# Deeper input ring for the first node phase, index-building transfers moved to the ScalarE queue, and the first residual added on VectorE

A Trainium2 kernel in raw Bass, reviewed for correctness before it was run.

## The reference

~~~python
import numpy as np
import jax
import jax.numpy as jnp
def _softmax(x, axis=-1):
    return jax.nn.softmax(x, axis=axis)
def _gelu(x):
    return jax.nn.gelu(x, approximate=True)
def _silu(x):
    return jax.nn.silu(x)
def _sigmoid(x):
    return jax.nn.sigmoid(x)
def _layernorm(x, axis=-1, eps=1e-05):
    m = jnp.mean(x, axis=axis, keepdims=True)
    v = jnp.var(x, axis=axis, keepdims=True)
    return (x - m) / jnp.sqrt(v + eps)
def _scatter_add(tgt, idx, src, axis=0):
    return tgt.at[idx].add(src)
def _segment_sum(src, seg, n):
    return jax.ops.segment_sum(src, seg, n)
kernel_name = 'mk_gnn_resnorm_d2_gnn_r16_177302'
def setup_inputs(seed: int=0):
    np.random.seed(seed)
    _w = jnp.asarray
    def _rec_inputs():
        import jax
        import jax.numpy as jnp
        _gk = jax.random.key(seed)
        x = -0.0001126 + 1 * jax.random.normal(jax.random.fold_in(_gk, 1), (6250, 256), jnp.float32)
        src = jax.random.randint(jax.random.fold_in(_gk, 2), (100000,), 0, 6250, jnp.int32)
        dst = jax.random.randint(jax.random.fold_in(_gk, 3), (100000,), 0, 6250, jnp.int32)
        _o = jnp.argsort(dst, stable=True)
        src = src[_o]
        dst = dst[_o]
        return (x, src, dst)
    x, src, dst = _rec_inputs()
    def _L0_gnn_setup():
        import jax, jax.numpy as jnp
        import numpy as np
        H, C = (4, 64)
        NEG_SLOPE = 0.2
        def _gatv2_layer(x, src, dst, n, Wl, Wr, att, b):
            xl = (x @ Wl).reshape(n, H, C)
            xr = (x @ Wr).reshape(n, H, C)
            e = jax.nn.leaky_relu(xl[src] + xr[dst], NEG_SLOPE)
            logits = jnp.einsum('ehc,hc->eh', e, att)
            m = jax.ops.segment_max(logits, dst, num_segments=n)
            ex = jnp.exp(logits - m[dst])
            denom = jax.ops.segment_sum(ex, dst, num_segments=n)
            alpha = ex / (denom[dst] + 1e-16)
            msg = xl[src] * alpha[:, :, None]
            out = jax.ops.segment_sum(msg, dst, num_segments=n)
            return out.reshape(n, H * C) + b
        key = jax.random.key(seed)
        ks = jax.random.split(key, 10)
        N, E, F = (1875, 30000, 256)
        x = jax.random.normal(ks[0], (N, F), dtype=jnp.float32)
        edge_index = jax.random.randint(ks[1], (2, E), 0, N, dtype=jnp.int64)
        s = 1.0 / np.sqrt(F)
        def w(k, shape):
            return jax.random.uniform(k, shape, jnp.float32, -s, s)
        return {'x': x, 'edge_index': edge_index, 'Wl1': w(ks[2], (F, H * C)), 'Wr1': w(ks[3], (F, H * C)), 'att1': w(ks[4], (H, C)), 'b1': jnp.zeros((H * C,), jnp.float32), 'Wl2': w(ks[5], (F, H * C)), 'Wr2': w(ks[6], (F, H * C)), 'att2': w(ks[7], (H, C)), 'b2': jnp.zeros((H * C,), jnp.float32)}
    _L0_gnn_all = _L0_gnn_setup()
    _L0_gnn_in = {k: v for k, v in _L0_gnn_all.items() if k in ('Wl1', 'Wr1', 'att1', 'b1', 'Wl2', 'Wr2', 'att2', 'b2')}
    del _L0_gnn_all
    def _L1_gnn_setup():
        import jax, jax.numpy as jnp
        import numpy as np
        ALPHA = 0.2
        N_NODES, N_EDGES, N_FEAT, N_HID, N_HEADS = (3125, 50000, 256, 32, 8)
        key = jax.random.key(seed)
        k_h, k_w, k_a, k_s, k_d = jax.random.split(key, 5)
        h = jax.random.normal(k_h, (N_NODES, N_FEAT), dtype=jnp.float32)
        W = jax.random.normal(k_w, (N_HEADS, N_FEAT, N_HID), dtype=jnp.float32) * 0.05
        a = jax.random.normal(k_a, (N_HEADS, 2 * N_HID), dtype=jnp.float32) * 0.05
        src = jax.random.randint(k_s, (N_EDGES,), 0, N_NODES, dtype=jnp.int32)
        dst = jax.random.randint(k_d, (N_EDGES,), 0, N_NODES, dtype=jnp.int32)
        return {'h': h, 'W': W, 'a': a, 'src': src, 'dst': dst}
    _L1_gnn_all = _L1_gnn_setup()
    _L1_gnn_in = {k: v for k, v in _L1_gnn_all.items() if k in ('W', 'a')}
    del _L1_gnn_all
    return {'x': x, 'src': src, 'dst': dst, 'L0_gnn_Wl1': _L0_gnn_in['Wl1'], 'L0_gnn_Wr1': _L0_gnn_in['Wr1'], 'L0_gnn_att1': _L0_gnn_in['att1'], 'L0_gnn_b1': _L0_gnn_in['b1'], 'L0_gnn_Wl2': _L0_gnn_in['Wl2'], 'L0_gnn_Wr2': _L0_gnn_in['Wr2'], 'L0_gnn_att2': _L0_gnn_in['att2'], 'L0_gnn_b2': _L0_gnn_in['b2'], 'L1_gnn_W': _L1_gnn_in['W'], 'L1_gnn_a': _L1_gnn_in['a']}
def reference(x, src, dst, L0_gnn_Wl1, L0_gnn_Wr1, L0_gnn_att1, L0_gnn_b1, L0_gnn_Wl2, L0_gnn_Wr2, L0_gnn_att2, L0_gnn_b2, L1_gnn_W, L1_gnn_a):
    import jax
    import jax.numpy as jnp
    def _L0_gnn_ref(x, edge_index, Wl1, Wr1, att1, b1, Wl2, Wr2, att2, b2):
        import jax, jax.numpy as jnp
        import numpy as np
        H, C = (4, 64)
        NEG_SLOPE = 0.2
        def _gatv2_layer(x, src, dst, n, Wl, Wr, att, b):
            xl = (x @ Wl).reshape(n, H, C)
            xr = (x @ Wr).reshape(n, H, C)
            e = jax.nn.leaky_relu(xl[src] + xr[dst], NEG_SLOPE)
            logits = jnp.einsum('ehc,hc->eh', e, att)
            m = jax.ops.segment_max(logits, dst, num_segments=n)
            ex = jnp.exp(logits - m[dst])
            denom = jax.ops.segment_sum(ex, dst, num_segments=n)
            alpha = ex / (denom[dst] + 1e-16)
            msg = xl[src] * alpha[:, :, None]
            out = jax.ops.segment_sum(msg, dst, num_segments=n)
            return out.reshape(n, H * C) + b
        n = x.shape[0]
        loops = jnp.arange(n, dtype=edge_index.dtype)
        src = jnp.concatenate([edge_index[0], loops])
        dst = jnp.concatenate([edge_index[1], loops])
        h = _gatv2_layer(x, src, dst, n, Wl1, Wr1, att1, b1)
        h = jax.nn.elu(h)
        h = _gatv2_layer(h, src, dst, n, Wl2, Wr2, att2, b2)
        return h
    def _L1_gnn_ref(h, W, a, src, dst):
        import jax, jax.numpy as jnp
        import numpy as np
        ALPHA = 0.2
        N_NODES, N_EDGES, N_FEAT, N_HID, N_HEADS = (3125, 50000, 256, 32, 8)
        N = h.shape[0]
        H, _, D = W.shape
        Wh = jnp.einsum('nf,hfd->hnd', h, W)
        a1, a2 = (a[:, :D], a[:, D:])
        s1 = jnp.einsum('hnd,hd->hn', Wh, a1)
        s2 = jnp.einsum('hnd,hd->hn', Wh, a2)
        e = jax.nn.leaky_relu(s1[:, src] + s2[:, dst], ALPHA)
        seg_max = jax.vmap(lambda x: jax.ops.segment_max(x, dst, num_segments=N))(e)
        ex = jnp.exp(e - seg_max[:, dst])
        denom = jax.vmap(lambda x: jax.ops.segment_sum(x, dst, num_segments=N))(ex)
        attn = ex / denom[:, dst]
        msg = attn[:, :, None] * Wh[:, src]
        out = jax.vmap(lambda m: jax.ops.segment_sum(m, dst, num_segments=N))(msg)
        return jnp.transpose(out, (1, 0, 2)).reshape(N, H * D)
    edge_index = jnp.stack([src, dst])
    x = _layernorm(x + _L0_gnn_ref(x, edge_index, L0_gnn_Wl1, L0_gnn_Wr1, L0_gnn_att1, L0_gnn_b1, L0_gnn_Wl2, L0_gnn_Wr2, L0_gnn_att2, L0_gnn_b2), axis=-1)
    x = _layernorm(x + _L1_gnn_ref(x, L1_gnn_W, L1_gnn_a, src, dst), axis=-1)
    return x
_drawn_inputs = setup_inputs
def setup_inputs(seed=0):
    import zlib
    import numpy as np
    out = dict(_drawn_inputs(seed))
    spreads = {'L0_gnn_b1': (0.0, 0.1), 'L0_gnn_b2': (0.0, 0.1)}
    factors = {'L0_gnn_Wr1': 36.158, 'L0_gnn_att1': 8.0, 'L0_gnn_Wr2': 64.0, 'L0_gnn_att2': 64.0}
    for name, (base, spread) in spreads.items():
        noise = np.random.default_rng([zlib.crc32(name.encode()), seed]).standard_normal(out[name].shape)
        drawn = base * np.exp(spread * noise) if base else spread * noise
        out[name] = jnp.asarray(drawn.astype(out[name].dtype))
    for name, factor in factors.items():
        out[name] = (out[name] * factor).astype(out[name].dtype)
    return out
~~~

## The kernel before

This version passed the check below.

Parts that the change does not touch are left out, as marked.

~~~python
from contextlib import ExitStack
import concourse.bass as bass
from concourse import mybir
P = 128
GI = 16
Q = 4
K4 = GI // Q
ATT0 = K4 - 1
D = 256
ROW = D + 8
WIN = 9 * GI - 1
BIG = 1e30
SLOPE = 0.2
EPS = 1e-5
ALU = mybir.AluOpType
ACT = mybir.ActivationFunctionType
AX = mybir.AxisListType
F32 = mybir.dt.float32
BF16 = mybir.dt.bfloat16
I32 = mybir.dt.int32
DVE = mybir.EngineType.DVE
PE = mybir.EngineType.PE
# ... lines 23 to 31 left out
def gnn_program(nc, x, src, dst, wl1, wr1, att1, b1, wl2, wr2, att2, b2, w_gat, a_gat, out):
    N = out.shape[0]
    CHUNKS = dst.shape[0]
    TILES = x.shape[0] // P
    ITEMS = CHUNKS + TILES - 1
    NG = ITEMS // GI
    NB, BS = cut(ITEMS)
    CB, CS = cut(CHUNKS)
    assert NG % 2 == 0 and NG >= 4 and N % P and TILES >= 4
    FB = 4
    LAST = N - (TILES - 1) * P
    tab = [nc.dram_tensor(f"table{l}", (TILES * P, ROW), F32, kind="Internal").ap() for l in range(3)]
    hx_dram = nc.dram_tensor("hx_dram", (TILES * P, D), F32, kind="Internal").ap()
    idx_dram = nc.dram_tensor("idx_dram", (NG, P, GI), I32, kind="Internal").ap()
    rel_dram = nc.dram_tensor("rel_dram", (ITEMS, P), BF16, kind="Internal").ap()
    key_dram = nc.dram_tensor("key_dram", (ITEMS * P + 2,), F32, kind="Internal").ap()
    flag_dram = nc.dram_tensor("flag_dram", (ITEMS, 4 * P), F32, kind="Internal").ap()
    with ExitStack() as ctx:
        def sb(name, shape, dt=F32):
            return ctx.enter_context(nc.sbuf_tensor(name, shape, dt))
        def psum(name, shape):
            return ctx.enter_context(nc.psum_tensor(name, shape, F32))
        def sem(name):
            return ctx.enter_context(nc.semaphore(name))
# ... lines 56 to 60 left out
        G = sb("gathered", [P, 2, GI, ROW])
# ... lines 62 to 72 left out
        DT = sb("DT", [P, 2, GI * P], BF16)
# ... lines 74 to 108 left out
        W = sb("W", [P, 2, 544])
# ... lines 110 to 149 left out
        key = carve(NB * P)[0:BS].rearrange("p (b e) -> p b e", b=NB)
        prev = carve(NB * P)[0:BS].rearrange("p (b e) -> p b e", b=NB)
        nxt = carve(NB * P)[0:BS].rearrange("p (b e) -> p b e", b=NB)
        flg = carve(NB * 4 * P)[0:BS].rearrange("p (b f e) -> p b f e", b=NB, f=4)
        relbf = carve(NB * P // 2).bitcast(BF16)[0:BS].rearrange("p (b e) -> p b e", b=NB)
        srcf, lastf = prev, dstf
        KI = max(ITEMS, P)
        assert KI <= 8 * P
        iota_k_i = flags[:].rearrange("p b f e -> p (b f e)")[:, 0:KI].bitcast(I32)
        kbig = carve(KI)
        cols = carve(16 * 8)
        cmp = x3[:].rearrange("p t s r -> p (t s r)") if CB * ITEMS <= TILES * 3 * D else sb("cmp", [P, CB * ITEMS], BF16)[:]
        cmp = cmp[0:CS, 0:CB * ITEMS].rearrange("p (j k) -> p j k", j=CB)
        kf = carve(16)
        ki = carve(48).bitcast(I32).rearrange("p (a c) -> p a c", a=3)
        pre_ld = sem("pre_ld")
        pre_iota = sem("pre_iota")
        pre_ones = sem("pre_ones")
        pre_v = sem("pre_v")
        pre_pe = sem("pre_pe")
        pre_act = sem("pre_act")
        pre_gather = sem("pre_gather")
        pre_rel = sem("pre_rel")
        pre_key = sem("pre_key")
        pre_shift = sem("pre_shift")
        pre_flag = sem("pre_flag")
        pre_idx = sem("pre_idx")
        pre_acc = sem("pre_acc")
        w_in = sem("w_in")
        att_in = sem("att_in")
        w_ready = sem("w_ready")
        w_step = sem("w_step")
        h_in = [sem(f"h_in{b}") for b in range(2)]
        own_in = [sem(f"own_in{b}") for b in range(4)]
        res_in = [sem(f"res_in{b}") for b in range(4)]
        res8_in = [sem(f"res8_in{b}") for b in range(8)]
        h_ready = sem("h_ready")
        h_turned = sem("h_turned")
        ht_ready = sem("ht_ready")
        mm_done = sem("mm_done")
        xls_ready = sem("xls_ready")
        xr_ready = sem("xr_ready")
        self_ready = sem("self_ready")
        split_done = sem("split_done")
        rest_done = sem("rest_done")
        middle_done = sem("middle_done")
        s3_zero = sem("s3_zero")
        s3_step = sem("s3_step")
        p0_ready = sem("p0_ready")
        p1_ready = sem("p1_ready")
        sub1_done = sem("sub1_done")
        sub2_done = sem("sub2_done")
        self_z = sem("self_z")
        sum_ready = sem("sum_ready")
        merge_in = sem("merge_in")
        merge_exp = sem("merge_exp")
        node_step = sem("node_step")
        stat_step = sem("stat_step")
        mean_ready = sem("mean_ready")
        rstd_step = sem("rstd_step")
        elu_step = sem("elu_step")
        o_ready = sem("o_ready")
        self_step = sem("self_step")
        den_step = sem("den_step")
        acc_zero = sem("acc_zero")
        elu_exp = sem("elu_exp")
        var_ready = sem("var_ready")
        std_ready = sem("std_ready")
        acc_read = sem("acc_read")
        stored = [sem(f"stored{b}") for b in range(2)]
        hx_stored = [sem(f"hx_stored{b}") for b in range(4)]
# ... lines 221 to 260 left out
        def tally():
            seen = []
            def of(signal):
                return next((c for c in seen if c[0] is signal), None)
            def up(signal, n=1):
# ... lines 266 to 301 left out
        HALF = [(TILES + 1) // 2, TILES // 2]
        QUARTER = [(TILES + 3 - b) // 4 for b in range(4)]
        def tiles(eng, *parts, ring=2, apart=0):
            deepest = max(lag for _, lag in parts)
            def step(j, bit):
# ... lines 307 to 347 left out
        def _(sp):
# ... lines 349 to 369 left out
                                         a_gat[:, s * 32:(s + 1) * 32].partition_broadcast(P)).then_inc(w_in, 16)
                    if l > 0:
                        sp.dma_start(bias[:], (b1, b2)[l - 1].partition_broadcast(P)).then_inc(w_in, 16)
            def attention_blocks(l):
                att = (att1, att2)[l]
                with nc.allow_non_contiguous_dma(reason="256 attention weights as columns"):
                    for h in range(4):
                        r, q = h % 2, h // 2
                        sp.dma_start(attpad[r * 64:(r + 1) * 64, q, ATT0 + K4 * h:ATT0 + 1 + K4 * h],
                                     att[h:h + 1, :].rearrange("o c -> c o")).then_inc(att_in, 16)
            def rows(t):
                return bass.ds(t * P, P)
            def node_loads(l, *more):
                ring = 4 if l > 1 else 2
                def load(t, b, h):
                    if not (static(t) and t < ring):
                        if l == 0:
                            sp.wait_ge(h_turned, t - 1)
                        elif l == 1:
                            sp.wait_ge(acc_read, t - 1)
                        elif l == 2:
                            sp.wait_ge(acc_read, t + ((l - 1) * TILES - 3))
                    if l == 0:
                        sp.dma_start(hbuf[:, b, :], x[rows(t), :]).then_inc(h_in[b], 16)
                    if l in (1, 2):
                        sp.dma_start(own[:, b, :], tab[l - 1][rows(t), :]).then_inc(own_in[b], 16)
                    if l == 2:
                        if not (static(t) and t < ring):
                            sp.wait_ge(sum_ready, t - 3)
                        sp.dma_start(res[:, b, :], x[rows(t), :]).then_inc(res_in[b], 16)
                    if l == 3:
                        if not (static(t) and t < 8):
                            sp.wait_ge(sum_ready, t + (TILES - 7))
                        sp.dma_start(res8[:, b, :], hx_dram[rows(t), :]).then_inc(res8_in[b], 16)
                def store(t, b, h):
                    T = t + l * TILES
                    if l == 3:
                        sp.wait_ge(h_ready, t + (2 * TILES + 1))
                        if static(t) and t == TILES - 1:
                            sp.dma_start(out[t * P:N, :], hbuf[0:LAST, b % 4, :]).then_inc(out_stored[b % 4], 16)
                        else:
                            sp.dma_start(out[rows(t), :], hbuf[:, b % 4, :]).then_inc(out_stored[b % 4], 16)
                        return
                    sp.wait_ge(xls_ready, T + 1)
                    sp.dma_start(tab[l][rows(t), :], xls[:, b % 2, :]).then_inc(stored[b % 2], 16)
                def keep(t, b, h):
                    sp.wait_ge(h_ready, t + (TILES + 1))
                    sp.dma_start(hx_dram[rows(t), :], hbuf[:, b, :]).then_inc(hx_stored[b], 16)
                if l == 2:
                    tiles(sp, (load, 0), (store, 8), (keep, 6), ring=4)
                elif l == 3:
                    tiles(sp, (load, 0), (store, 11), ring=8)
                else:
                    tiles(sp, (load, 0), (store, 4 + l), *more, apart=APART if l == 0 else 0)
                if l == 3:
                    for b in range(4):
                        sp.wait_ge(out_stored[b], 16 * QUARTER[b])
            def group_loads(l):
                H = heads(l)
                def body(gh, b):
                    G1 = gh * 2 + (b + l * NG)
                    k0 = (gh * 2 + b) * GI
                    if not (static(G1) and G1 < 2):
                        sp.wait_ge(dt_free, 1)
                        take(sp, (dt_free, 1))
                    sp.dma_start(idx[:, b, :], idx_dram[bass.ds(gh * 2 + b, 1)].rearrange("o p i -> p (o i)")).then_inc(idx_in[b], 16)
                    sp.dma_start(DT[:, b, :], rel_dram[bass.ds(k0, GI), :].rearrange("k e -> (k e)").partition_broadcast(P)).then_inc(relb_in[b], 16)
                    if not (static(G1) and G1 < 2):
                        sp.wait_ge(flags_free, 1)
                        take(sp, (flags_free, 1))
                    if l == 2:
                        sp.dma_start(flags[:, b].rearrange("p f e -> p (f e)"),
                                     flag_dram[bass.ds(k0, GI), :].unsqueeze(0).to_broadcast([H, GI, 4 * P])).then_inc(flags_in[b], 16)
                    else:
                        of_group = flag_dram[bass.ds(k0, GI), :].rearrange("(k a) f -> a k f", a=Q)
                        for a in range(Q):
                            sp.dma_start(flags[a * (P // Q):a * (P // Q) + H * K4, b].rearrange("p f e -> p (f e)"),
                                         of_group[a].unsqueeze(0).to_broadcast([H, K4, 4 * P])).then_inc(flags_in[b], 16)
                    with nc.allow_non_contiguous_dma(reason="one flag of each chunk, for each head"):
                        for r, (f, e) in enumerate(((2, P - 1), (3, 0))):
                            of = flag_dram[bass.ds(k0, GI), f * P + e:f * P + e + 1].rearrange("k o -> o k")
                            sp.dma_start(spans[0:1, b, r, 1 - r:GI + 1 - r], of).then_inc(spans_in[b], 16)
                body(0, 0)
                body(0, 1)
                if l < 2:
                    weights(l + 1)
                sp.addr_align(256, max_nops=0)
                with sp.Fori(1, NG // 2) as j:
                    body(j, 0)
                    body(j, 1)
            weights(0)
            sp.wait_ge(pre_ones, 1)
            attention_blocks(0)
            def indices(t, b, h):
                if static(t) and t == REL_STORED:
                    sp.wait_ge(pre_v, PV_REL)
                    sp.dma_start(rel_dram.rearrange("(b p) e -> p b e", p=BS), relbf).then_inc(pre_rel, 16)
                    flat = key_dram[1:1 + ITEMS * P].rearrange("(b p e) -> p b e", p=BS, e=P)
                    sp.dma_start(flat, key).then_inc(pre_key, 16)
                    sp.dma_start(key_dram[0:1], zeros[0:1, 0:1]).then_inc(pre_key, 16)
                    sp.dma_start(key_dram[1 + ITEMS * P:2 + ITEMS * P], zeros[0:1, 0:1]).then_inc(pre_key, 16)
                if static(t) and t == SHIFTED:
                    sp.wait_ge(pre_key, 48)
                    sp.wait_ge(pre_act, 3)
                    sp.dma_start(prev, key_dram[0:ITEMS * P].rearrange("(b p e) -> p b e", p=BS, e=P)).then_inc(pre_shift, 16)
                    sp.dma_start(nxt, key_dram[2:2 + ITEMS * P].rearrange("(b p e) -> p b e", p=BS, e=P)).then_inc(pre_shift, 16)
                    sp.dma_start(idx_dram.rearrange("g p i -> p g i"), src_items.rearrange("p (g i) -> p g i", i=GI)).then_inc(pre_idx, 16)
                if static(t) and t == FLAGS_STORED:
                    sp.wait_ge(pre_v, PV_FLAG)
                    sp.dma_start(flag_dram.rearrange("(b p) f -> p b f", p=BS), flg.rearrange("p b f e -> p b (f e)")).then_inc(pre_flag, 16)
            node_loads(0, (indices, 0))
            sp.wait_ge(pre_rel, 16)
            sp.wait_ge(pre_flag, 16)
            sp.wait_ge(pre_idx, 16)
            for l in range(3):
                group_loads(l)
                if l < 2:
                    sp.wait_ge(edge_done, l + 1)
                if l == 0:
                    attention_blocks(1)
                if l == 2:
                    sp.wait_ge(edge_done, 3)
                    for b in range(4):
                        sp.wait_ge(hx_stored[b], 16 * QUARTER[b])
                node_loads(l + 1)
        @block.gpsimd
        def _(pool):
            nc.gpsimd.memset(ones_b[:], 1.0)
            nc.gpsimd.memset(zeros[:], 0.0)
            nc.gpsimd.memset(eps_col[:], EPS)
            nc.gpsimd.memset(xls[:], 0.0)
# ... lines 501 to 503 left out
            nc.gpsimd.iota(ki[:, 2, 0:NB], [[BS, NB]], base=0, channel_multiplier=1).then_inc(pre_iota, 1)
            pool.wait_ge(pre_v, PV_COL)
            for b in range(NB):
                for to, frm in ((g_dst, dst), (g_src, src)):
# ... lines 508 to 512 left out
            def node_pool(l):
                def clear(t, b, h):
                    if not (static(t) and t == 0 and l == 1):
                        pool.wait_ge(acc_zero, t + (l - 1) * TILES)
                    pool.wait_ge(acc_read, t + ((l - 1) * TILES + 1))
                    carry_wait(1)
                    if l == 2:
                        nc.gpsimd.tensor_copy(s3[:, bass.ds(t, 1), :, :].rearrange("p o s c -> p (o s c)"),
                                              zeros[:, 0:1].to_broadcast([P, 3 * WIN])).then_inc(s3_zero, 1)
                    nc.gpsimd.tensor_copy(acc[:, bass.ds(t, 1), :].rearrange("p o r -> p (o r)"),
                                          zeros[:, 0:1].to_broadcast([P, ROW])).then_inc(acc_zero, 1)
                def rest(t, b, h):
                    if not (static(t) and t == 0):
# ... lines 526 to 539 left out
                def biased(t, b, h):
                    pool.wait_ge(acc_read, t + 1)
                    nc.gpsimd.tensor_tensor(tmp[:, b, :], tmp[:, b, :], bias[:], ALU.add).then_inc(o_ready, 1)
                def self_sum(t, b, h):
                    pool.wait_ge(p0_ready, t + 1)
# ... lines 545 to 592 left out
        def _(act):
            act.wait_ge(pre_pe, 2)
            for b in range(NB):
                ins = nc.scalar.activation(t_row[0:1, b * BS:(b + 1) * BS], pX[0:1, b // FB, (b % FB) * BS:(b % FB + 1) * BS], ACT.Copy)
            ins.then_inc(pre_act, 1)
            def indices(t, b, h):
                if static(t) and t == REL_COPIED:
                    act.wait_ge(pre_pe, 3)
                    for k in range(NB):
                        ins = nc.scalar.activation(rel_items[:, k * BS:(k + 1) * BS], turned_block(k), ACT.Copy)
                    ins.then_inc(pre_act, 1)
                if static(t) and t == SRC_COPIED:
                    act.wait_ge(pre_pe, 4)
                    for k in range(NB):
                        ins = nc.scalar.activation(src_items[:, k * BS:(k + 1) * BS], turned_block(k), ACT.Copy)
                    ins.then_inc(pre_act, 1)
                if static(t) and t == LAST_COPIED:
                    act.wait_ge(pre_pe, 5)
                    for k in range(NB):
                        ins = nc.scalar.activation(last_items[:, k * BS:(k + 1) * BS], turned_block(k), ACT.Copy)
                    ins.then_inc(pre_act, 1)
            def node_act(l):
                def exponent(t, b, h):
                    act.wait_ge(o_ready, t + 1)
                    if not (static(t) and t < 2):
                        act.wait_ge(h_ready, t - 1)
                    nc.scalar.activation(ex[:, b, :], tmp[:, b, :], ACT.Exp).then_inc(elu_exp, 1)
                def normal(t, b, h):
                    act.wait_ge(var_ready, t + ((l - 2) * TILES + 1))
                    if not (static(t) and t < 4):
                        if l == 2:
                            act.wait_ge(h_turned, t + (l * TILES - 3))
                            act.wait_ge(hx_stored[b], h * 16)
                        else:
                            b4, h4 = by_four(b, h)
                            act.wait_ge(out_stored[b4], h4 * 16)
                    nc.scalar.activation(hbuf[:, b % 4, :], pSum[b], ACT.Identity, scale=small[:, 3, b, 0:1],
                                         bias=small[:, 3, b, 1:2]).then_inc(h_ready, 1)
                def root(t, b, h):
# ... lines 632 to 637 left out
                def turned(t, b, h):
                    b, h = by_two(b, h) if l == 2 else (b, h)
                    act.wait_ge(h_turned, t + (l * TILES + 1))
                    if not (l == 0 and static(t) and t < 2):
                        act.wait_ge(mm_done, t + (l * TILES - 1))
                    nc.scalar.activation(hT[:, b, :], pZ[:, b, 0:D], ACT.Copy).then_inc(ht_ready, 1)
                def products(t, b, h):
                    T = t + l * TILES
# ... lines 646 to 694 left out
            def edge_act(l):
                H = heads(l)
# ... lines 697 to 758 left out
        def _(pe):
            pe.wait_ge(pre_v, PV_CMP)
            pe.wait_ge(pre_ones, 1)
            for b in range(NB):
# ... lines 763 to 765 left out
            mm.then_inc(pre_pe, 1)
            pe.wait_ge(pre_v, PV_COL)
            def row_turn(bank, colf):
                for b in range(NB):
                    mm = nc.tensor.transpose(bank[0:1, b // FB, (b % FB) * BS:(b % FB + 1) * BS], colf(b), ident[0:BS, 0:BS])
                return mm
            def block_turn(tile):
                for k in range(NB):
                    mm = nc.tensor.transpose(turned_block(k), tile[:, k, :], ident[0:BS, 0:BS])
                return mm
            row_turn(pX, lambda b: kf[0:BS, b:b + 1]).then_inc(pre_pe, 1)
            pe.wait_ge(pre_act, 1)
            def indices(t, b, h):
                if static(t) and t == REL_TURNED:
                    pe.wait_ge(pre_v, PV_REL)
                    block_turn(rel).then_inc(pre_pe, 1)
                if static(t) and t == SRC_TURNED:
                    pe.wait_ge(pre_act, 2)
                    block_turn(srcf).then_inc(pre_pe, 1)
                if static(t) and t == LAST_TURNED:
                    pe.wait_ge(pre_v, PV_FLAG)
                    pe.wait_ge(pre_act, 3)
                    block_turn(lastf).then_inc(pre_pe, 1)
            def node_pe(l):
                if l:
                    pe.wait_ge(edge_done, l)
                if l < 2:
                    pe.wait_ge(w_ready, l + 1)
                elif l == 2:
                    pe.wait_ge(w_step, W_STEPS[2])
                def residual(t, b, h):
                    if l == 2:
                        pe.wait_ge(res_in[b], (h + 1) * 16)
                        if not (static(t) and t < 4):
                            pe.wait_ge(h_ready, t + (TILES - 3))
                        nc.tensor.matmul(pSum[b], ones_bf, bias3, start=True, stop=False)
                        nc.tensor.matmul(pSum[b], ident[:], res[:, b, :], start=False, stop=False)
                    else:
                        pe.wait_ge(res8_in[b], (h + 1) * 16)
                        if not (static(t) and t < 8):
                            pe.wait_ge(h_ready, t + (2 * TILES - 7))
                        nc.tensor.matmul(pSum[b], ident[:], res8[:, b, :], start=True, stop=False)
                def total(t, b, h):
                    pe.wait_ge(acc_read, t + ((l - 1) * TILES + 1))
                    nc.tensor.matmul(pSum[b], ident[:], tmp[:, b % 4, :], start=False, stop=True).then_inc(sum_ready, 1)
                def turn_h(t, b, h):
                    T = t + l * TILES
                    if l == 0:
                        pe.wait_ge(h_in[b], (h + 1) * 16)
                    else:
                        pe.wait_ge(h_ready, t + ((l - 1) * TILES + 1))
# ... lines 817 to 819 left out
                    for q in range(2):
                        mm = nc.tensor.transpose(pZ[:, two, q * P:(q + 1) * P], hbuf[:, b, q * P:(q + 1) * P], ident[:])
                    mm.then_inc(h_turned, 1)
                def products(t, b, h):
                    T = t + l * TILES
# ... lines 825 to 831 left out
                    for q in range(2):
                        mm = nc.tensor.matmul(pX[:, b, 0:width], hT[:, b, q * P:(q + 1) * P], W[:, q, 0:width],
                                              start=(q == 0), stop=(q == 1))
                    if l < 2:
                        for q in range(2):
                            mm = nc.tensor.matmul(pR[:, b, 0:D], hT[:, b, q * P:(q + 1) * P], W[:, q, D + 4:2 * D + 4],
                                                  start=(q == 0), stop=(q == 1))
                    mm.then_inc(mm_done, 1)
                def rest1(t, b, h):
                    pe.wait_ge(p0_ready, t + 1)
                    nc.tensor.matmul(pR[:, b, 0:D], minus_b, part(t, 0), start=False, stop=True,
                                     skip_group_check=True).then_inc(sub1_done, 1)
                def rest2(t, b, h):
                    pe.wait_ge(p1_ready, t + 1)
                    nc.tensor.matmul(pR[:, b, 0:D], minus_b, part(t, 1), start=False, stop=True,
                                     skip_group_check=True).then_inc(sub2_done, 1)
                if l == 0:
                    tiles(pe, (turn_h, 0), (products, 1), (indices, 0), apart=APART)
                elif l == 1:
                    tiles(pe, (rest1, 3), (products, 2), (rest2, 3), (turn_h, 1))
                elif l == 2:
                    tiles(pe, (products, 5), (turn_h, 4), (residual, 0), (total, 0), ring=4)
                else:
                    tiles(pe, (residual, 0), (total, 0), ring=8)
            def edge_pe(l):
                H = heads(l)
                if l != 1:
                    pe.wait_ge(split_done, TILES + l // 2)
                if l < 2:
                    pe.wait_ge(xr_ready, (l + 1) * TILES)
# ... lines 862 to 866 left out
                def body(gh, b, first, second, late):
# ... lines 868 to 877 left out
                    def expand(i, freed):
# ... lines 879 to 900 left out
                        mm.then_inc(zt_done, 1)
                    def scores(k, more):
                        pe.wait_ge(relu_done, up(relu_done, more))
                        for q in range(2):
                            for a in range(Q):
                                nc.tensor.matmul(pL[a * (P // Q):(a + 1) * (P // Q), 0:P], attpad[:, q, ATT0 - k:ATT0 - k + P // Q],
                                                 relu_slot(Q * k + a)[:, q * P:(q + 1) * P], start=(k == 0 and q == 0), stop=False)
                    for i in range(GI):
                        freed = (l < 2 or i % 4 == 0) and (late if i <= GI // 2 else second)
                        if second and i == 6:
                            pe.wait_ge(dif_ready, up(dif_ready))
                            nc.tensor.transpose(pM[:, P:2 * P], dif[:], ident[:])
                            nc.tensor.transpose(pM[:, 0:P], mT[:], ident[:]).then_inc(dif_turned, 1)
                        if first and l < 2:
                            expand(i, freed)
                        if second and i == 0:
# ... lines 917 to 919 left out
                            nc.tensor.matmul(pL[:, 0:P], lin[:], ident[:], is_transpose=True,
                                             start=False, stop=True).then_inc(logits_done, 1)
                        if first and l < 2 and i > 0 and i % Q == 0:
                            if second and i == Q:
# ... lines 924 to 931 left out
                        if second:
                            if i == 2:
                                pe.wait_ge(scan_done, up(scan_done))
                                nc.tensor.transpose(pM[0:1, 0:P], F1[:, 0:1], ident[:])
                                nc.tensor.transpose(pM[0:1, P:2 * P], B1[:, 0:1], ident[:]).then_inc(ends_turned, 1)
                            if i == 4:
                                pe.wait_ge(carry_ready, up(carry_ready))
                                nc.tensor.matmul(pM[:, 256:258], carry_in[:], ident[:, 0:33:32], start=True, stop=True).then_inc(carry_turned, 1)
                            if i == 8:
                                pe.wait_ge(fx_ready, up(fx_ready))
                                nc.tensor.matmul(pM[:, 264:264 + H], ones_row[:], fr[:, 2, 0:H], start=True, stop=True).then_inc(fx_spread, 1)
                        at = weighed(i, b, second, late)
                        if at:
# ... lines 945 to 949 left out
                            if i % 2 and not closing:
                                pe.wait_ge(wg_done, up(wg_done))
                            nc.tensor.matmul(pS[:, i % 4, 0:ROW], Dm[:, i % 8, :], G[:, at[0], at[1], :], start=True, stop=True).then_inc(seg_done, 1)
                        if first and i % 4 == 3 and i + 1 < GI:
                            load_tiles()
# ... lines 955 to 964 left out
        def _(dve):
            v = nc.vector
            n_pre = [0]
            def pre(ins, mark=None):
                n_pre[0] += 1
                ins.then_inc(pre_v, 1)
                dve.wait_ge(pre_v, n_pre[0])
                assert mark is None or mark == n_pre[0], (mark, n_pre[0])
            dve.wait_ge(pre_iota, 1)
# ... lines 974 to 995 left out
            v.memset(end_row[:], -BIG)
            def indices(t, b, h):
                if not static(t):
                    return
# ... lines 1000 to 1020 left out
                if t == FLAGS:
                    dve.wait_ge(pre_shift, 32)
                    pre(v.tensor_tensor(dstf, key, prev, ALU.is_equal))
                if t == FLAGS + 1:
# ... lines 1025 to 1037 left out
            def clear_sums():
                dve.wait_ge(pre_flag, 16)
                dve.wait_ge(pre_rel, 16)
                dve.wait_ge(pre_act, 4)
                pre(v.memset(acc_mem[:, 0:TILES * ROW], 0.0), PV_END)
            n_w = [0]
# ... lines 1044 to 1047 left out
            def column_sums(l, q, s):
                H = heads(l)
# ... lines 1050 to 1069 left out
            def identities():
                v.tensor_scalar(att_pos, attb[:, 0, :], 1.0 - SLOPE, None, ALU.mult)
                v.tensor_scalar(minus_b, ident[:], -1.0, None, ALU.mult).then_inc(w_ready, 1)
            def scale_attention(l):
                dve.wait_ge(att_in, 64 * (l + 1))
                v.tensor_scalar(attpad[:], attpad[:], 1.0 - SLOPE, None, ALU.mult).then_inc(att_ready, 1)
            def node_dve(l):
                H = heads(l - 1)
                HT = H * TILES
# ... lines 1079 to 1115 left out
                def merged_two(t, b, h):
                    if b % 2:
                        return
                    n = pair(t)
                    of = slice(b % 4, b % 4 + n)
                    def by_head(ap):
                        return ap.rearrange("p n (h c) -> p n h c", h=H)
                    def spread_heads(ap):
                        return ap[:, bass.ds(t, n), :].unsqueeze(3).to_broadcast([P, n, H, D // H])
                    num = acc[:, bass.ds(t, n), 0:D]
                    if not (static(t) and t < 4):
                        dve.wait_ge(sum_ready, t + ((l - 2) * TILES - 4 + n))
                    if l == 3:
                        v.tensor_tensor(by_head(tmp[:, of, :]), by_head(num), spread_heads(rd), ALU.mult).then_inc(acc_read, n)
                    else:
                        for k in range(n):
                            dve.wait_ge(own_in[b + k], (h + (HALF[b + k] if b + k < 2 else 0) + 1) * 16)
                        mine = by_head(own[:, of, 0:D])
                        v.tensor_tensor(mine, mine, spread_heads(wx), ALU.mult)
                        v.tensor_tensor(by_head(tmp[:, of, :]), by_head(num), spread_heads(wn), ALU.mult).then_inc(node_step, n)
                        dve.wait_ge(node_step, t + ((l - 1) * TILES + n))
                        v.tensor_tensor(tmp[:, of, :], tmp[:, of, :], own[:, of, 0:D], ALU.add).then_inc(acc_read, n)
                    if static(t) and t == EARLY - 2:
                        denominators(slice(EARLY, TILES), 1)
                def merged(t, b, h):
                    num = acc[:, bass.ds(t, 1), 0:D].rearrange("p o r -> p (o r)")
                    to = tmp[:, b, :]
                    if l > 1 and not (static(t) and t < 4):
                        dve.wait_ge(sum_ready, t + ((l - 2) * TILES - 3))
                    if l == 1 and not (static(t) and t < 2):
                        dve.wait_ge(h_ready, t - 1)
                    if l == 3:
                        v.tensor_tensor(hv(to), hv(num), of_tile(rd, t), ALU.mult).then_inc(acc_read, 1)
                        return
                    dve.wait_ge(own_in[b], (h + (l - 1) * (HALF[b] if b < 2 else 0) + 1) * 16)
                    v.tensor_tensor(hv(own[:, b, 0:D]), hv(own[:, b, 0:D]), of_tile(wx, t), ALU.mult)
                    v.tensor_tensor(hv(to), hv(num), of_tile(wn, t), ALU.mult).then_inc(node_step, 1)
                    dve.wait_ge(node_step, t + ((l - 1) * TILES + 1))
                    v.tensor_tensor(to, to, own[:, b, 0:D], ALU.add).then_inc(acc_read, 1)
                    if l == 1:
                        if static(t) and t == 2:
                            scale_attention(1)
                def stats(t, b, h):
                    dve.wait_ge(sum_ready, t + ((l - 2) * TILES + 1))
                    if not (static(t) and t < (8 if l == 3 else 4)):
                        dve.wait_ge(h_ready, t + ((l - 1) * TILES - (7 if l == 3 else 3)))
                    v.bn_stats(small[:, 0, b, 0:6], pSum[b]).then_inc(stat_step, 1)
                    dve.wait_ge(stat_step, 1)
                    v.bn_aggr(small[:, 1, b, 0:2], small[:, 0, b, 0:6]).then_inc(mean_ready, 1)
# ... lines 1165 to 1176 left out
                def elu(t, b, h):
                    dve.wait_ge(elu_exp, t + 1)
                    if not (static(t) and t < 2):
                        dve.wait_ge(h_turned, t + (l * TILES - 1))
                    v.tensor_scalar(ex[:, b, :], ex[:, b, :], 1.0, -1.0, ALU.min, ALU.add).then_inc(elu_step, 1)
                    dve.wait_ge(elu_step, t + 1)
                    v.scalar_tensor_tensor(hbuf[:, b, :], tmp[:, b, :], 0.0, ex[:, b, :], ALU.max, ALU.add).then_inc(h_ready, 1)
                def self_add(t, b, h):
                    dve.wait_ge(self_z, t + 1)
# ... lines 1186 to 1193 left out
                def self_score(t, b, h):
                    T = t
# ... lines 1196 to 1240 left out
            def edge_dve(l):
                H = heads(l)
                RW = H * (GI + 1)
                HG = P
# ... lines 1245 to 1386 left out
PV_CMP, PV_COL, PV_REL, PV_FLAG, PV_END = 7, 12, 23, 29, 30
OWN = 6
REL_TURNED, REL_COPIED, REL_STORED = OWN + 11, OWN + 11, OWN + 12
SRC_TURNED, SRC_COPIED, SHIFTED = OWN + 13, OWN + 13, OWN + 16
FLAGS = OWN + 18
FLAGS_STORED, LAST_TURNED, LAST_COPIED = FLAGS + 11, FLAGS + 10, FLAGS + 10
APART = FLAGS + 12
W_IN = [48, 112, 192]
W_STEPS = [6, 12, 27]
EARLY = 4
IOTA = 288
def kernel(**inputs):
# ... lines 1399 to 1416 left out
    aps = [nc.dram_tensor(f"in_{k}", a.shape, mybir.dt.from_np(a.dtype), kind="ExternalInput").ap() for k, a in arrays.items()]
    out = nc.dram_tensor("out_0", (n, D), F32, kind="ExternalOutput").ap()
# ... lines 1419 to 1422 left out
~~~

## The change

The first node phase now streams node features through four `hbuf` slots instead of two. The transfers that build the edge index tables, apart from the two one-element writes to `key_dram`, leave the SP queue for ScalarE's, so within `node_loads(0)` SP only feeds tiles and stores results. In the merge before the first layer norm, VectorE adds the residual rows of `x` to the weighted self term. TensorE therefore drops one fp32 identity matmul per tile, and the residual load needs one wait fewer.

~~~diff
--- before.py
+++ after.py
@@ -178,9 +178,9 @@
         w_in = sem("w_in")
         att_in = sem("att_in")
         w_ready = sem("w_ready")
         w_step = sem("w_step")
-        h_in = [sem(f"h_in{b}") for b in range(2)]
+        h_in = [sem(f"h_in{b}") for b in range(4)]
         own_in = [sem(f"own_in{b}") for b in range(4)]
         res_in = [sem(f"res_in{b}") for b in range(4)]
         res8_in = [sem(f"res8_in{b}") for b in range(8)]
         h_ready = sem("h_ready")
@@ -203,8 +203,9 @@
         sum_ready = sem("sum_ready")
         merge_in = sem("merge_in")
         merge_exp = sem("merge_exp")
         node_step = sem("node_step")
+        res_step = sem("res_step")
         stat_step = sem("stat_step")
         mean_ready = sem("mean_ready")
         rstd_step = sem("rstd_step")
         elu_step = sem("elu_step")
@@ -378,14 +379,14 @@
                         sp.dma_start(attpad[r * 64:(r + 1) * 64, q, ATT0 + K4 * h:ATT0 + 1 + K4 * h],
                                      att[h:h + 1, :].rearrange("o c -> c o")).then_inc(att_in, 16)
             def rows(t):
                 return bass.ds(t * P, P)
-            def node_loads(l, *more):
-                ring = 4 if l > 1 else 2
+            def node_loads(l):
+                ring = 2 if l == 1 else 4
                 def load(t, b, h):
                     if not (static(t) and t < ring):
                         if l == 0:
-                            sp.wait_ge(h_turned, t - 1)
+                            sp.wait_ge(h_turned, t - 3)
                         elif l == 1:
                             sp.wait_ge(acc_read, t - 1)
                         elif l == 2:
                             sp.wait_ge(acc_read, t + ((l - 1) * TILES - 3))
@@ -393,10 +394,8 @@
                         sp.dma_start(hbuf[:, b, :], x[rows(t), :]).then_inc(h_in[b], 16)
                     if l in (1, 2):
                         sp.dma_start(own[:, b, :], tab[l - 1][rows(t), :]).then_inc(own_in[b], 16)
                     if l == 2:
-                        if not (static(t) and t < ring):
-                            sp.wait_ge(sum_ready, t - 3)
                         sp.dma_start(res[:, b, :], x[rows(t), :]).then_inc(res_in[b], 16)
                     if l == 3:
                         if not (static(t) and t < 8):
                             sp.wait_ge(sum_ready, t + (TILES - 7))
@@ -418,10 +417,12 @@
                 if l == 2:
                     tiles(sp, (load, 0), (store, 8), (keep, 6), ring=4)
                 elif l == 3:
                     tiles(sp, (load, 0), (store, 11), ring=8)
+                elif l == 0:
+                    tiles(sp, (load, 0), (store, 6), ring=4, apart=APART)
                 else:
-                    tiles(sp, (load, 0), (store, 4 + l), *more, apart=APART if l == 0 else 0)
+                    tiles(sp, (load, 0), (store, 5))
                 if l == 3:
                     for b in range(4):
                         sp.wait_ge(out_stored[b], 16 * QUARTER[b])
             def group_loads(l):
@@ -459,26 +460,11 @@
                     body(j, 1)
             weights(0)
             sp.wait_ge(pre_ones, 1)
             attention_blocks(0)
-            def indices(t, b, h):
-                if static(t) and t == REL_STORED:
-                    sp.wait_ge(pre_v, PV_REL)
-                    sp.dma_start(rel_dram.rearrange("(b p) e -> p b e", p=BS), relbf).then_inc(pre_rel, 16)
-                    flat = key_dram[1:1 + ITEMS * P].rearrange("(b p e) -> p b e", p=BS, e=P)
-                    sp.dma_start(flat, key).then_inc(pre_key, 16)
-                    sp.dma_start(key_dram[0:1], zeros[0:1, 0:1]).then_inc(pre_key, 16)
-                    sp.dma_start(key_dram[1 + ITEMS * P:2 + ITEMS * P], zeros[0:1, 0:1]).then_inc(pre_key, 16)
-                if static(t) and t == SHIFTED:
-                    sp.wait_ge(pre_key, 48)
-                    sp.wait_ge(pre_act, 3)
-                    sp.dma_start(prev, key_dram[0:ITEMS * P].rearrange("(b p e) -> p b e", p=BS, e=P)).then_inc(pre_shift, 16)
-                    sp.dma_start(nxt, key_dram[2:2 + ITEMS * P].rearrange("(b p e) -> p b e", p=BS, e=P)).then_inc(pre_shift, 16)
-                    sp.dma_start(idx_dram.rearrange("g p i -> p g i"), src_items.rearrange("p (g i) -> p g i", i=GI)).then_inc(pre_idx, 16)
-                if static(t) and t == FLAGS_STORED:
-                    sp.wait_ge(pre_v, PV_FLAG)
-                    sp.dma_start(flag_dram.rearrange("(b p) f -> p b f", p=BS), flg.rearrange("p b f e -> p b (f e)")).then_inc(pre_flag, 16)
-            node_loads(0, (indices, 0))
+            sp.dma_start(key_dram[0:1], zeros[0:1, 0:1]).then_inc(pre_key, 16)
+            sp.dma_start(key_dram[1 + ITEMS * P:2 + ITEMS * P], zeros[0:1, 0:1]).then_inc(pre_key, 16)
+            node_loads(0)
             sp.wait_ge(pre_rel, 16)
             sp.wait_ge(pre_flag, 16)
             sp.wait_ge(pre_idx, 16)
             for l in range(3):
@@ -610,8 +596,21 @@
                     act.wait_ge(pre_pe, 5)
                     for k in range(NB):
                         ins = nc.scalar.activation(last_items[:, k * BS:(k + 1) * BS], turned_block(k), ACT.Copy)
                     ins.then_inc(pre_act, 1)
+                if static(t) and t == REL_STORED:
+                    act.wait_ge(pre_v, PV_REL)
+                    act.dma_start(key_dram[1:1 + ITEMS * P].rearrange("(b p e) -> p b e", p=BS, e=P), key).then_inc(pre_key, 16)
+                    act.dma_start(rel_dram.rearrange("(b p) e -> p b e", p=BS), relbf).then_inc(pre_rel, 16)
+                if static(t) and t == SHIFTED:
+                    act.wait_ge(pre_key, 48)
+                    act.wait_ge(pre_act, 3)
+                    act.dma_start(prev, key_dram[0:ITEMS * P].rearrange("(b p e) -> p b e", p=BS, e=P)).then_inc(pre_shift, 16)
+                    act.dma_start(nxt, key_dram[2:2 + ITEMS * P].rearrange("(b p e) -> p b e", p=BS, e=P)).then_inc(pre_shift, 16)
+                    act.dma_start(idx_dram.rearrange("g p i -> p g i"), src_items.rearrange("p (g i) -> p g i", i=GI)).then_inc(pre_idx, 16)
+                if static(t) and t == FLAGS_STORED:
+                    act.wait_ge(pre_v, PV_FLAG)
+                    act.dma_start(flag_dram.rearrange("(b p) f -> p b f", p=BS), flg.rearrange("p b f e -> p b (f e)")).then_inc(pre_flag, 16)
             def node_act(l):
                 def exponent(t, b, h):
                     act.wait_ge(o_ready, t + 1)
                     if not (static(t) and t < 2):
@@ -794,13 +793,11 @@
                 elif l == 2:
                     pe.wait_ge(w_step, W_STEPS[2])
                 def residual(t, b, h):
                     if l == 2:
-                        pe.wait_ge(res_in[b], (h + 1) * 16)
                         if not (static(t) and t < 4):
                             pe.wait_ge(h_ready, t + (TILES - 3))
                         nc.tensor.matmul(pSum[b], ones_bf, bias3, start=True, stop=False)
-                        nc.tensor.matmul(pSum[b], ident[:], res[:, b, :], start=False, stop=False)
                     else:
                         pe.wait_ge(res8_in[b], (h + 1) * 16)
                         if not (static(t) and t < 8):
                             pe.wait_ge(h_ready, t + (2 * TILES - 7))
@@ -845,9 +842,9 @@
                     pe.wait_ge(p1_ready, t + 1)
                     nc.tensor.matmul(pR[:, b, 0:D], minus_b, part(t, 1), start=False, stop=True,
                                      skip_group_check=True).then_inc(sub2_done, 1)
                 if l == 0:
-                    tiles(pe, (turn_h, 0), (products, 1), (indices, 0), apart=APART)
+                    tiles(pe, (turn_h, 0), (products, 1), (indices, 0), ring=4, apart=APART)
                 elif l == 1:
                     tiles(pe, (rest1, 3), (products, 2), (rest2, 3), (turn_h, 1))
                 elif l == 2:
                     tiles(pe, (products, 5), (turn_h, 4), (residual, 0), (total, 0), ring=4)
@@ -1132,10 +1129,14 @@
                             dve.wait_ge(own_in[b + k], (h + (HALF[b + k] if b + k < 2 else 0) + 1) * 16)
                         mine = by_head(own[:, of, 0:D])
                         v.tensor_tensor(mine, mine, spread_heads(wx), ALU.mult)
                         v.tensor_tensor(by_head(tmp[:, of, :]), by_head(num), spread_heads(wn), ALU.mult).then_inc(node_step, n)
+                        for k in range(n):
+                            dve.wait_ge(res_in[b + k], (h + 1) * 16)
+                        v.tensor_tensor(res[:, of, :], res[:, of, :], own[:, of, 0:D], ALU.add).then_inc(res_step, n)
                         dve.wait_ge(node_step, t + ((l - 1) * TILES + n))
-                        v.tensor_tensor(tmp[:, of, :], tmp[:, of, :], own[:, of, 0:D], ALU.add).then_inc(acc_read, n)
+                        dve.wait_ge(res_step, t + n)
+                        v.tensor_tensor(tmp[:, of, :], tmp[:, of, :], res[:, of, :], ALU.add).then_inc(acc_read, n)
                     if static(t) and t == EARLY - 2:
                         denominators(slice(EARLY, TILES), 1)
                 def merged(t, b, h):
                     num = acc[:, bass.ds(t, 1), 0:D].rearrange("p o r -> p (o r)")
~~~

## The check

The check is the build for the chip, then a run in the instruction-level simulator with its race detector on. The run must end, and the outputs must be finite and agree with the reference within bounds. The ways it can end:

A. it passes
B. a data race: two accesses to the same memory (SBUF, PSUM or DRAM) that nothing orders, a PSUM bank conflict among them
C. a semaphore race: a wait that different increments can meet, or an increment or clear that is not ordered with a wait and can change what the wait sees
D. deadlock or hang: instructions wait on each other for ever, whether the build finds the cycle, the simulator stops, or the run times out
E. NaN or inf turns up in an output or on the way
F. wrong values: finite, but they differ from the reference by more than the check allows
G. a read of memory that was never written or still holds another tile's data, or an access out of bounds
H. the build refuses the kernel: no space, an operand or instruction that the hardware rules do not allow, or a check of the builder such as low-precision accumulation
I. the chip stops the program with an error

## The review, before the run

**Layer-0 ring.** Load `t` writes `hbuf[:, t % 4]` after `sp.wait_ge(h_turned, t - 3)`, so tile `t-4` has been transposed. TensorE runs with `ring=4` and waits `h_in[b] >= (h + 1) * 16`, which matches one 16 per slot per four tiles. `store` already uses `b % 2`. Load `t` needs at most the store of about tile `t-10`, and SP has issued stores through `t-7`, so the longer lag makes no cycle. `APART` is 36, a multiple of 4. `products` indexes two-slot `hT`, `pX` and `pR` by `b`. The elided lines must fold `b` for layer 0 as well as layer 2, and that cannot be seen.

**Index transfers.** `pre_key` totals 3 × 16 = 48 and the wait asks for all of it, so two issuing queues do no harm. `zeros` is set ahead of the `pre_ones` signal that SP waits for.
- `key` and `relbf` are guarded by `act.wait_ge(pre_v, PV_REL)`, and `flg` by `PV_FLAG`.
- `prev` aliases `srcf`. Its overwrite follows `pre_act >= 3`, hence `pre_pe >= 4`, so the transpose has read it.
- SP inherits the order through `pre_rel`, `pre_flag` and `pre_idx`.
- ScalarE already waits for `pre_pe` 3 and 5 one step earlier, so its new `pre_v` waits add no cycle.
- `FLAGS_STORED` = 35 is the last static step before the loop. It fires if ScalarE's `indices` part has lag 0, as TensorE's has.
- VectorE at step 24 needs ScalarE's step 22, which fits the normal tile flow.

**Residual load.** Removing `sp.wait_ge(sum_ready, t - 3)` is sound. `res` is now read only on VectorE, and the last add signals `acc_read`. The load waits for `acc_read >= t + TILES - 3`, which covers tile `t-4` in the same slot. Counts for `res_in[b + k]` are `(h + 1) * 16`; the semaphore is used only in layer 2, so no `HALF` offset is needed. `res_step` reaches `t + n` after each pair. On TensorE, `pSum` still starts with the bias matmul and stops in `total`.

**VectorE order in `merged_two`, the least trusted place.** For a pair at `t` with `n = 2`:
1. `v.tensor_tensor(mine, mine, spread_heads(wx), ALU.mult)` writes `own` and signals nothing.
2. The multiply into `tmp` signals `node_step`.
3. `dve.wait_ge(res_in[b + k], ...)` waits for a load that does not depend on step 1.
4. `v.tensor_tensor(res[:, of, :], res[:, of, :], own[:, of, 0:D], ALU.add)` reads `own`.
5. Only then come the waits on `node_step` and `res_step`.

In the old code, `node_step` was awaited before anything read the scaled `own`. It covered step 1 through in-order completion. The new add reads `own` ahead of that wait, and no other semaphore shows that step 1 has completed. Program order on VectorE is not a visibility fence: the Trainium skill's VectorE page says the drain does not make a same-engine read-after-write safe.

That page also measured one intervening VectorE op hiding the stale read, and step 2 is such an op, so silicon might return good values. A detector that orders by semaphores has no edge here, and this kernel consistently waits after dependent VectorE steps (`pre`, `elu_step`, `stat_step`). The final add is covered for `tmp` and `res`. Moving the `node_step` wait above step 4 would close the gap.

**Numerics.** The residual moves from an fp32 identity matmul to an fp32 add, which is harmless. Shapes agree at `[P, n, 256]`.

Chances: A 0.22, B 0.61, C 0.02, D 0.05, E 0.01, F 0.02, G 0.02, H 0.05, I 0.00

Forecast: B

## The result

The version failed with a data race.

~~~text
RaceCondition: Single-core race (core 0)
READ(gathered) without proper synchronization with prior op WRITE(gathered) which is DVE instruction #6662, but this READ is only synchronized with DVE instructions through #6661.
Prior Instruction I-22906 : DVE TensorTensor wait:S[own_in1]>=400 out=[dt.float32@gathered_set+3392:[[8448, 128], [264, 2], [1, 256]]] in=[dt.float32@gathered_set+3392:[[8448, 128], [264, 2], [1, 256]], dt.float32@gathered_set+7792:[[8448, 128], [1, 8], [0, 64]]] op=AluOpType.mult 
Current Instruction I-22910 : DVE TensorTensor out=[dt.float32@gathered_set+2368:[[8448, 128], [1, 512]]] in=[dt.float32@gathered_set+2368:[[8448, 128], [1, 512]], dt.float32@gathered_set+3392:[[8448, 128], [264, 2], [1, 256]]] op=AluOpType.add  update:S[res_step]+=2
~~~

## The repair

A later version passed the same check. Against the failing version:

~~~diff
--- before.py
+++ after.py
@@ -1122,24 +1122,24 @@
                     num = acc[:, bass.ds(t, n), 0:D]
                     if not (static(t) and t < 4):
                         dve.wait_ge(sum_ready, t + ((l - 2) * TILES - 4 + n))
                     if l == 3:
                         v.tensor_tensor(by_head(tmp[:, of, :]), by_head(num), spread_heads(rd), ALU.mult).then_inc(acc_read, n)
                     else:
                         for k in range(n):
                             dve.wait_ge(own_in[b + k], (h + (HALF[b + k] if b + k < 2 else 0) + 1) * 16)
                         mine = by_head(own[:, of, 0:D])
-                        v.tensor_tensor(mine, mine, spread_heads(wx), ALU.mult)
-                        v.tensor_tensor(by_head(tmp[:, of, :]), by_head(num), spread_heads(wn), ALU.mult).then_inc(node_step, n)
+                        v.tensor_tensor(mine, mine, spread_heads(wx), ALU.mult).then_inc(node_step, n)
+                        v.tensor_tensor(by_head(tmp[:, of, :]), by_head(num), spread_heads(wn), ALU.mult)
                         for k in range(n):
                             dve.wait_ge(res_in[b + k], (h + 1) * 16)
+                        dve.wait_ge(node_step, t + ((l - 1) * TILES + n))
                         v.tensor_tensor(res[:, of, :], res[:, of, :], own[:, of, 0:D], ALU.add).then_inc(res_step, n)
-                        dve.wait_ge(node_step, t + ((l - 1) * TILES + n))
                         dve.wait_ge(res_step, t + n)
                         v.tensor_tensor(tmp[:, of, :], tmp[:, of, :], res[:, of, :], ALU.add).then_inc(acc_read, n)
                     if static(t) and t == EARLY - 2:
                         denominators(slice(EARLY, TILES), 1)
                 def merged(t, b, h):
                     num = acc[:, bass.ds(t, 1), 0:D].rearrange("p o r -> p (o r)")
                     to = tmp[:, b, :]
                     if l > 1 and not (static(t) and t < 4):
                         dve.wait_ge(sum_ready, t + ((l - 2) * TILES - 3))
~~~

## Why

The fault is in `merged_two`, in the order of the waits around the added residual step. The VectorE code issues, in this order:

1. `v.tensor_tensor(mine, mine, spread_heads(wx), ALU.mult)`, which rewrites `own` in place and signals nothing.
2. The multiply of `num` into `tmp`, which carries `.then_inc(node_step, n)`.
3. `dve.wait_ge(res_in[b + k], (h + 1) * 16)` for each tile of the pair.
4. `v.tensor_tensor(res[:, of, :], res[:, of, :], own[:, of, 0:D], ALU.add)`, which reads the rewritten `own`.
5. `dve.wait_ge(node_step, ...)`, then `dve.wait_ge(res_step, t + n)`, then the final add.

In the passing version nothing read the scaled `own` until after the `node_step` wait. That increment sits on step 2, which VectorE finishes after step 1, so the one wait covered both multiplies. The change put a new reader of `own` ahead of that wait. The `res_in` waits in between concern a DMA and say nothing about step 1.

The message matches this. The prior instruction multiplies in place at `gathered_set+3392`, has no update, and is DVE #6662. The current one adds that region into `gathered_set+2368` and updates `res_step` by 2. It is known to follow VectorE work only through #6661, the instruction just before the multiply.

The trip can be counted. With 6250 nodes and P = 128, TILES is 49, so `HALF` is [25, 24]. The printed wait `S[own_in1]>=400` is 25 × 16. The code's formula gives (h + 24 + 1) × 16 for slot 1, so h = 0. That makes it the first pair of the layer-2 phase, tiles 0 and 1, so the report does not need a slot to be used again. The `node_step` value that would have helped is 0 + 49 + 2 = 51. Nothing waits for it until after the read.

In the repair, the decisive line is `dve.wait_ge(node_step, t + ((l - 1) * TILES + n))`, moved above the `res` add. The repair also moves the increment from the `tmp` multiply to the `own` multiply. The total per pair is unchanged, so the threshold is unchanged.

The `tmp` multiply now carries no signal of its own. The final add is still ordered behind it, because `res_step` is raised by the `res` add, which follows that multiply in VectorE order. This is the same kind of in-order cover the earlier version relied on.

The repair is a cure, not a silencing: the reader now waits for the completion of the instruction it depends on. Moving the increment alone would leave the read ahead of the wait. Moving the wait alone should be enough, since the passing version let a `node_step` increment on the later multiply vouch for the earlier one. That smaller form was not run. Moving the increment probably just lets the wait end sooner, also not run.

The rest of the change does not appear in the repair: the four-slot `hbuf` ring, the transfers moved to ScalarE, and the removed `sum_ready` wait and identity matmul. The repaired version passed with them in place, so they are not the cause. The runs do not show what values the racing read would have returned, since the report is about ordering only.

## On a chip

Harm on a chip is possible but not shown. The Trainium skill's VectorE page says the drain does not make a same-engine read-after-write safe and that stale reads were measured between consecutive VectorE operations, but also that one intervening VectorE operation removed the effect. The `tmp` multiply intervenes here, so the data may well have come out right without any wait to guarantee it; no run on a chip is shown.

## The review in hindsight

The forecast was right, and the review named the two instructions in the report. The deciding step was listing the VectorE operations of `merged_two` in code order and asking which semaphore vouches for step 1 when step 4 reads `own`. The sentence "The new add reads `own` ahead of that wait, and no other semaphore shows that step 1 has completed" is what the tool reported.

The review also noticed that the old wait had covered both multiplies through in-order completion. It did not mistake the `res_in` wait for cover, and its suggestion to move the `node_step` wait above the add is the essential half of the repair.

One flaw is order: the place the review itself called least trusted came after three sections that did not turn out to be the cause. A smaller gap is that it did not count the first pair. That would have shown the wait value 51 and that tiles 0 and 1 already race.

## What to carry to other kernels

When a new instruction is inserted into a chain on one engine, list its inputs and find, for each, the wait that lies between its producer and the insertion point. A wait that used to cover a producer does nothing for a reader placed above it. A wait on a DMA semaphore orders the DMA's data and whatever the DMA's issuer had itself waited for, not other earlier work of the waiting engine. An unsignalled compute instruction can be covered by a later signalled one on the same engine, as here on VectorE, but that cover does not reach a reader placed ahead of the wait on that signal.
